# A change to a kernel

A Trainium2 kernel in raw Bass. Each change is traced through the code before it is run; then its result is given, and at the end why.

## The inputs

From the reference program:

~~~python
kernel_name = 'mk_seq_postln_d1_jaxref_r4_80aa3b'
~~~

The reference program's inputs, by name, type and shape:

~~~text
L0_attn_x: float32 [8, 512, 256]
L0_attn_ln1_w: float32 [256]
L0_attn_ln1_b: float32 [256]
L0_attn_Wqk: float32 [64, 256]
L0_attn_bqk: float32 [64]
L0_attn_Wv: float32 [512, 256]
L0_attn_bv: float32 [512]
L0_attn_Wg: float32 [512, 256]
L0_attn_bg: float32 [512]
L0_attn_Wo: float32 [256, 512]
L0_attn_bo: float32 [256]
L0_attn_ln2_w: float32 [256]
L0_attn_ln2_b: float32 [256]
L0_attn_gamma: float32 [4, 64]
L0_attn_beta: float32 [4, 64]
L0_attn_pos_emb: float32 [65]
L0_ffn_Wfc_s: float32 [256, 1024]
L0_ffn_bfc_s: float32 [1024]
L0_ffn_Wproj_s: float32 [1024, 256]
L0_ffn_bproj_s: float32 [256]
L0_ffn_Wr: float32 [256, 8]
L0_ffn_Wfc: float32 [8, 256, 1024]
L0_ffn_bfc: float32 [8, 1024]
L0_ffn_Wproj: float32 [8, 1024, 256]
L0_ffn_bproj: float32 [8, 256]
~~~

## The kernel

This version passes the check below. Parts that the changes do not touch are left out, as marked.

~~~python
from contextlib import ExitStack
import numpy as np
import concourse.bass as bass
from concourse import mybir
F32 = mybir.dt.float32
F32R = mybir.dt.float32r
BF16 = mybir.dt.bfloat16
I32 = mybir.dt.int32
U32 = mybir.dt.uint32
ALU = mybir.AluOpType
ACT = mybir.ActivationFunctionType
AX = mybir.AxisListType.X
P = 128
B, T, D = 8, 512, 256
N = B * T
QK = 64
E = 512
G = 64
MAX_REL = 32
HID = 1024
NE = 8
KD = D // P
KE = E // P
KH = HID // P
TT = T // P
NT = N // P
S = 512
ST = S // P
HS = S // 2
HT = HS // P
SHARED = N // S
FIRST = SHARED - 3
BIG, SMALL, ONES = 12, 8, 7
ROUTED = BIG + SMALL
COLS = BIG * ST + SMALL * HT + ONES
assert BIG % 2 == 0 and SMALL % 2 == 0 and COLS == (2 * N - NE) // P + NE
BLOCKS = ROUTED + ONES
ROW = D + 2
EPS = 1e-5
LO = 32
BR = LO + 1
RSQRT_SEED = float(0x5F3759DF)
BQK, GQ, GK, BQ, BK, L1W, L1B, BG = 0, 2, 4, 6, 8, 10, 12, 14
NVEC = 18
def is_int(n):
    return isinstance(n, int)
def size(r, small):
    return HT if (r >= BIG if is_int(r) else small) else ST
def tiles(r, small):
    if r >= BIG if is_int(r) else small:
        return BIG * (ST - HT) + r * HT
    return r * ST
def tile_of_one(o):
    return BIG * ST + SMALL * HT + o
def need(engine, sem, n):
    if not is_int(n) or n > 0:
        engine.wait_ge(sem, n)
class Links:
    def __init__(self, engine, sem):
        self.engine, self.sem, self.base, self.k, self.loop = engine, sem, 0, 0, None
    def __call__(self, instruction):
        self.k += 1
        instruction.then_inc(self.sem, 1)
        self.engine.wait_ge(self.sem, self.base + self.k)
    def total(self):
        return self.base + self.k
    def at(self, base):
        self.base, self.k = base, 0
    def enter(self, step, first, per_step):
        if not self.loop:
            self.loop = (self.total(), per_step)
        self.at(self.loop[0] + (step - first) * per_step)
    def leave(self):
        assert self.k == self.loop[1], (self.k, self.loop)
    def end(self, steps):
        self.at(self.loop[0] + steps * self.loop[1])
        self.loop = None
def rsqrt(nc, link, y, half, v, tmp):
    link(nc.vector.tensor_single_scalar(half, v.bitcast(I32), 1, ALU.logical_shift_right))
    link(nc.vector.tensor_scalar(y.bitcast(I32), half, -1.0, RSQRT_SEED, ALU.mult, ALU.add))
    for _ in range(3):
        link(nc.vector.tensor_tensor(tmp, y, y, ALU.mult))
        link(nc.vector.scalar_tensor_tensor(tmp, tmp, -0.5, v, ALU.mult, ALU.mult))
        link(nc.vector.scalar_tensor_tensor(y, tmp, 1.5, y, ALU.add, ALU.mult))
def root_refined(nc, link, y, root, v, tmp):
    link(nc.vector.reciprocal(y, root))
    link(nc.vector.tensor_tensor(tmp, y, y, ALU.mult))
    link(nc.vector.scalar_tensor_tensor(tmp, tmp, -0.5, v, ALU.mult, ALU.mult))
    link(nc.vector.scalar_tensor_tensor(y, tmp, 1.5, y, ALU.add, ALU.mult))
# ... lines 90 to 102 left out
def build(nc, a, out):
    ctx = ExitStack()
    def sem(name):
        return ctx.enter_context(nc.semaphore(name))
    XHL = nc.dram_tensor("x1_parts", (B, P, 2 * KD * T), F32, kind="Internal").ap()
    X1D = nc.dram_tensor("x1_rows", (N, ROW), F32, kind="Internal").ap()
    RES = nc.dram_tensor("residual_sums", (N + S, D), F32, kind="Internal").ap()
    BOTH = nc.dram_tensor("output_biases", (NE, D), F32, kind="Internal").ap()
    with ctx:
        keep = lambda n, s, t: ctx.enter_context(nc.sbuf_tensor("k_" + n, s, t))
# ... lines 113 to 116 left out
        SHW = 1 - FIRST % 2
# ... lines 118 to 125 left out
        bank = [ctx.enter_context(nc.psum_tensor(f"bank{i}", [P, 512], F32)) for i in range(8)]
        attention(nc, a, locals())
        experts(nc, a, out, locals())
def attention(nc, a, shared):
# ... lines 130 to 135 left out
    with ExitStack() as ctx:
        sb = lambda n, s, t=F32: ctx.enter_context(nc.sbuf_tensor("s_" + n, s, t))
        sem = lambda n: ctx.enter_context(nc.semaphore(n))
# ... lines 139 to 148 left out
        WR = P - 32
# ... lines 150 to 209 left out
        CONSTS = 5
        def stages(b):
            is_main, ahead = (not is_int(b) or b < B), (not is_int(b) or b < B - 1)
            return is_main, ahead, not is_int(b) or 1 <= b <= B, not is_int(b) or 2 <= b <= B + 1
        SETS, ROWS = (6, B + 2), 32
        def steps(engine, step, last_in_loop=B - 1, end=B + 2):
            for b in range(3):
                step(b)
            with engine.Fori(3, last_in_loop) as b:
                step(b)
            for b in range(last_in_loop, end):
                step(b)
        def rows_of(c):
            lo = c % (P // ROWS) * ROWS
            return slice(lo, lo + 2 * NE)
        def bidx(ap, b):
            return ap[bass.ds(b, 1)].rearrange("b p t d -> (b p) t d")
# ... lines 227 to 232 left out
            def load(done, *pairs):
                for dst, src in pairs:
                    sp.dma_start(dst, src).then_inc(done, 16)
# ... lines 236 to 250 left out
            def first_parts(n):
                done, dst = (((g_mm, 4 * B), (xTh[:, :, :], xTl[:, :, :])), ((o_mm, 2 * B), (uh[:, 0:KD, :], uh[:, KD:, :])))[n]
                sp.wait_ge(*done)
                sp.wait_ge(sh_st, 32 * (B - 2))
                for q in range(2):
                    sp.dma_start(dst[q].bitcast(F32), XHL[n].rearrange("p (q k n) -> q p k n", q=2, k=KD)[q]).then_inc(ld_xT[n], 16)
# ... lines 257 to 268 left out
                def queries_moved():
                    sp.wait_ge(lql_rd, b + 1)
                    sp.dma_start(lq[0:QK, :].bitcast(F32), qkr[QK:P, 1, :]).then_inc(lq_rd, 16)
# ... lines 272 to 321 left out
            def weights_hi(n):
                act.wait_ge(ld_w[n], 16)
                copy(weights[n][0][:], raws[n]).then_inc(wh_rd, 1)
            def x_transposed(b, chunks=range(KD)):
                for c in chunks:
                    act.wait_ge(xT_mm, 2 * b + c + 1)
                    nc.scalar.activation(xT[:, c, :], bank[(7, 0)[c]][:, :], ACT.Identity, scale=vec[:, L1W + c:L1W + c + 1],
                                         bias=vec[:, L1B + c:L1B + c + 1]).then_inc(xT_ev, 1)
                for c in chunks:
                    act.wait_ge(xT_ev, 1 if is_int(b) and b == 0 else 2 * b + c)
                    copy(xTh[:, c, :], xT[:, c, :]).then_inc(xTh_rd, 1)
            def normed(o, i, k, done, tiles=range(TT)):
                for t in tiles:
                    last = nc.scalar.activation(o[:, t, :], i[:, t, :], ACT.Identity, scale=rs[:, k + t:k + t + 1],
                                                bias=shift[:, k + t:k + t + 1])
                last.then_inc(done, 1)
            def expert_chunk(j):
                act.wait_ge(fc_mm, j + 1)
                need(act, hl_rd, j - 1)
                nc.scalar.activation(e_h[j % 2], bank[j % 2][:, :], ACT.Gelu_apprx_tanh, bias=bfc[SHW][:, j:j + 1]).then_inc(h_ev, 1)
                act.wait_ge(h_ev, j + 1)
                need(act, pj_mm, j - 3)
                copy(e_hh[j % 4], e_h[j % 2]).then_inc(hh_rd, 1)
            def beside(*chunks):
                for j in chunks:
                    expert_chunk(j)
# ... lines 348 to 350 left out
                def queries():
                    act.wait_ge(heads_rd, 2 * b + 2)
                    copy(lq[QK:P, :], heads[QK:P, 0, :]).then_inc(lqh_rd, 1)
                def keys():
                    act.wait_ge(kT_mm, b + 1)
                    copy(kT[:, :, :].rearrange("p t (o n) -> p t o n", o=2),
                         bank[4][:, :].rearrange("p (t o n) -> p t o n", t=TT, o=2)[:, :, 1:2, :].to_broadcast([P, TT, 2, QK])).then_inc(kT_ev, 1)
# ... lines 358 to 377 left out
                def ahead_normed():
                    act.wait_ge(scale_rd, b + 2)
                    act.wait_ge(xT_mm, 2 * b + 2)
                    normed(xn, x_in, 0, xn_ready)
# ... lines 382 to 456 left out
            def norm(o, i, k):
                return nc.vector.tensor_scalar(o, i, mean[:, k:k + 1], rs[:, k:k + 1], ALU.subtract, ALU.mult)
            def rstd(lo, hi):
                moments(nc, link, st[:, lo:hi, :], mean[:, lo:hi], var[:, lo:hi], tmp[:, lo:hi])
                rsqrt(nc, link, rs[:, lo:hi], half[:, lo:hi], var[:, lo:hi], tmp[:, lo:hi])
            def stats(tiles, k, wait=None):
                for t, ap in enumerate(tiles):
                    if wait:
                        wait(t)
                    last = nc.vector.bn_stats(st[:, k + t, :], ap)
                link(last)
            def shifts(lo, hi):
                stt(shift[:, lo:hi], mean[:, lo:hi], -1.0, rs[:, lo:hi], ALU.mult, ALU.mult).then_inc(scale_rd, 1)
            def xT_rest(b):
                for c in range(KD):
                    dve.wait_ge(xTh_rd, 2 * b + c + 1)
                    tt(xTl[:, c, :], xT[:, c, :], xTh[:, c, :].bitcast(F32), ALU.subtract).then_inc(xTl_rd, 1)
            def bias_rows(dst, src):
                link(nc.vector.tensor_copy(dst, src))
                tt(dst[LO:BR], src[LO:BR], dst[LO:BR].bitcast(F32), ALU.subtract).then_inc(tab_rd, 1)
            def beside(*chunks):
                for j in chunks:
                    dve.wait_ge(hh_rd, j + 1)
                    tt(e_hl[j % 4], e_h[j % 2], e_hh[j % 4].bitcast(F32), ALU.subtract).then_inc(hl_rd, 1)
# ... lines 481 to 503 left out
                def x1_rest():
                    for k in range(KD):
                        dve.wait_ge(x1h_rd, 2 * c + k + 1)
                        tt(x1l[:, k, :], x1T[:, k, :], x1h[:, k, :].bitcast(F32), ALU.subtract).then_inc(x1l_rd, 1)
# ... lines 508 to 518 left out
                def query_low():
                    dve.wait_ge(lqh_rd, b + 1)
                    tt(qkr[QK:P, 1, :], heads[QK:P, 0, :], lq[QK:P, :].bitcast(F32), ALU.subtract).then_inc(lql_rd, 1)
# ... lines 522 to 570 left out
                def rest(m):
                    dve.wait_ge(uh_rd, 4 * b + m + 1)
                    tt(ul[:, m, :], u[:, m, :], uh[:, m, :].bitcast(F32), ALU.subtract).then_inc(ul_rd, 1)
# ... lines 574 to 593 left out
            def weights_lo(n):
                dve.wait_ge(wh_rd, n + 1)
                tt(weights[n][1][:], raws[n], weights[n][0][:].bitcast(F32), ALU.subtract).then_inc(wl_rd, 1)
# ... lines 597 to 639 left out
            def three(o, wh, wl, xh, xl, start, stop):
                mm(o, wh, xl, start=start, stop=False)
                mm(o, wl, xh, start=False, stop=False)
                return mm(o, wh, xh, start=False, stop=stop)
            def transposes(src, banks, done):
                for c in range(KD):
                    for t in range(TT):
                        last = tr(bank[banks[c]][:, t * P:(t + 1) * P], src[:, t, c * P:(c + 1) * P], ident[:, :])
                    last.then_inc(done, 1)
# ... lines 649 to 668 left out
            def beside(*chunks):
                for j in chunks:
                    fc(j)
                    if j >= 2:
                        proj(j - 2)
# ... lines 674 to 830 left out
                        last_i = mm(bank[7][:, :], parts, x1l[:, k, :], start=False, stop=k == KD - 1)
                    last_i.then_inc(lt_mm, 1)
                if at(B):
                    beside(4, 5)
            def idle_products(n):
                for _ in range(n):
                    last = mm(bank[6][:, 0:D], bo2[:, 0:P], bo2[:, :], start=True, stop=True)
                last.then_inc(warm, 1)
            pe.wait_ge(zeroed, 2)
            idle_products(40)
            pe.wait_ge(ld_v0, 32)
            pe.wait_ge(xn_ready, 1)
            pe.wait_ge(xn_rest, TT // 2)
            transposes(xn, (7, 0), xT_mm)
            idle_products(8)
            for b in range(B + 3):
                step(b)
STEP_LINKS, BLOCK_LINKS, SMALL_LINKS = 33, 10, 6
def experts(nc, a, out, shared):
    ident, logits = (shared[k] for k in ("ident", "logits"))
    wstage, wfc1, wpj1, bfc = (shared[k] for k in ("wstage", "wfc1", "wpj1", "bfc"))
    xTh, xTl, uh, ld_xT = (shared[k] for k in ("xTh", "xTl", "uh", "ld_xT"))
    fc_mm, h_ev, hh_rd, hl_rd, pj_mm, bank = (shared[k] for k in ("fc_mm", "h_ev", "hh_rd", "hl_rd", "pj_mm", "bank"))
    XHL, X1D, RES, BOTH = (shared[k] for k in ("XHL", "X1D", "RES", "BOTH"))
    with ExitStack() as ctx:
        sb = lambda n, s, t=F32: ctx.enter_context(nc.sbuf_tensor("s_" + n, s, t))
        sem = lambda n: ctx.enter_context(nc.semaphore(n))
        SHW = shared["SHW"]
        wfc = [[sb(f"wfc0{p}", [P, KD, HID], F32R) for p in "hl"]]
        wpj = [[sb(f"wpj0{p}", [P, KH, D], F32R) for p in "hl"]]
        wfc.insert(SHW, wfc1)
        wpj.insert(SHW, wpj1)
        acc = sb("acc", [P, NT, D])
        HELD = B // 2
        w_one = acc[:, HELD * ST:, :].rearrange("p t d -> p (t d)").rearrange("p (c n) -> p c n", c=2)
        fc_one, pj_one = w_one[:, 0, :].rearrange("p (k n) -> p k n", k=KD), w_one[:, 1, :].rearrange("p (k n) -> p k n", k=KH)
        pick = acc[:, HELD * ST:, :].rearrange("p t d -> p (t d)").bitcast(BF16).rearrange("p (i n) -> p i n", n=P)
        until_map = sb("until_map", [P, 2 * NT * COLS])
        codes = until_map[:, :].bitcast(BF16).rearrange("p (i n) -> p i n", n=2 * COLS)
        xh, xl = [xTh, uh[:, 0:KD, :]], [xTl, uh[:, KD:, :]]
        xb = [sb(f"xb{i}", [P, ST, ROW]) for i in range(2)]
        RING = 4
        h = [sb(f"h{i}", [P, S]) for i in range(2)]
        hh = [sb(f"hh{i}", [P, S], F32R) for i in range(RING)]
        hl = [sb(f"hl{i}", [P, S], F32R) for i in range(RING)]
        y = sb("y", [P, ST, D])
        gated_bias = sb("gated_bias", [P, ST, D])
        bias_b = [sb(f"bias_b{i}", [P, D]) for i in range(2)]
        xb_one = sb("xb_one", [P, ROW])
        h_one, x_one = (until_map[:, lo * P:(lo + k) * P].rearrange("p (k n) -> p k n", n=P) for lo, k in ((0, KH), (KH, KD)))
        y_one, gated_one, bias_one = (until_map[:, HID + k * D:HID + k * D + D] for k in (1, 2, 3))
        bfc_one, gate_one, step_one = sb("bfc_one", [P, KH]), sb("gate_one", [P, 1]), sb("step_one", [P, 1])
        dest = sb("dest", [P, COLS], I32)
        token = sb("token", [P, COLS], I32)
        second, empty, code, found = (sb(n, [P, COLS]) for n in ("second", "empty", "code", "found"))
        gate = [sb(f"gate{i}", [P, ST]) for i in range(2)]
        step_gate = sb("step_gate", [P, ST])
        gates2 = sb("gates2", [P, NT, 2])
        slot_map = sb("slot_map", [P, 2 * COLS])
        total_of = [acc[:, b * TT:(b + 1) * TT, :].rearrange("p t d -> p (t d)") for b in range(B)]
        own_row = sb("own_row", [P, NT], I32)
        rt = [y[:, i, :].rearrange("p (e t) -> p e t", e=NE) for i in range(4)]
        choice = [xb[0][:, i, 0:NE * NT].rearrange("p (e t) -> p e t", e=NE) for i in range(2)]
        both = sb("both", [P, NE * NT], BF16)
        cnt = sb("cnt", [P, 8, NT])
        small_t = sb("small", [P, max(NE * MOST, BIG * NE)])
        n_big, n_small, n_one, start_big, start_small, start_one = (sb(n, [P, NE]) for n in (
            "n_big", "n_small", "n_one", "start_big", "start_small", "start_one"))
        units_i, odd_i = sb("units_i", [P, NE], I32), sb("odd_i", [P, NE], I32)
        odd, all_odd = sb("odd", [P, NE]), sb("all_odd", [P, 1])
        from_small, from_one, to_big, to_small, to_one = (sb(n, [P, NE]) for n in ("from_small", "from_one", "to_big", "to_small", "to_one"))
        slot, slot_p, slot_c = (sb(n, [P, 2, NT]) for n in ("slot", "slot_p", "slot_c"))
        slot_i = sb("slot_i", [P, 2, NT], I32)
        owner_f = sb("owner_f", [P, BLOCKS])
        owner = sb("owner", [P, BLOCKS], I32)
        cst = sb("cst", [P, a["route"].shape[1]])
        tri = sb("tri", [P, 2, P])
        trib = sb("trib", [P, 2, P], BF16)
        st = sb("mst", [P, NT, 6])
        var, tmp = (sb(n, [P, 3 * TT]) for n in ("mvar", "mtmp"))
        half = sb("mhalf", [P, 3 * TT], I32)
        mean, rs = sb("mmean", [P, NT]), sb("mrs", [P, NT])
        root = sb("mroot", [P, TT])
        last_var, root_rd = sem("last_variances_ready"), sem("last_roots_ready")
        fcb, yb = [bank[i] for i in (0, 1, 4, 5)], [bank[2:4], bank[6:8]]
        ld_tri = sem("masks_loaded")
        ld_c, gates_rd, gates_st = sem("route_consts_loaded"), sem("gates_ready"), sem("gates_stored")
        ld_w = [sem(f"expert_{n}_loaded") for n in ("fc", "pj")]
        ld_b, ld_xb, ld_y = [sem(f"expert_biases_loaded{i}") for i in range(2)], sem("slots_loaded"), [sem(f"results_loaded{i}") for i in range(B)]
        whi_rd = [sem(f"expert_{n}_hi_ready") for n in ("fc", "pj")]
        w_rd = [sem(f"expert_{n}_split") for n in ("fc", "pj")]
        ld_ob, ob_rd, ob_st = sem("output_biases_loaded"), sem("output_biases_added"), sem("output_biases_stored")
        ld_one, ld_one_b, ld_one_x = [sem(f"one_{n}_loaded") for n in ("fc", "pj")], sem("one_biases_loaded"), sem("one_slots_loaded")
        one_t, one_x, one_f, one_h, one_y = (sem(f"one_{n}") for n in ("transposed", "x_ready", "fc_product", "h_ready", "proj_product"))
        one_gate, one_bias, one_ev, one_out = (sem(f"one_{n}") for n in ("gate_ready", "bias_ready", "y_evacuated", "scattered"))
        one_own = sem("vector_own_one")
        t_mm, xh_rd, xl_rd = sem("slots_transposed"), sem("slots_hi_ready"), sem("slots_lo_ready")
        y_ev, y_out, gb_rd = sem("y_evacuated"), sem("results_scattered"), sem("gated_bias_ready")
        cum_rd, tri_rd, st_rd = sem("counts_read"), sem("masks_ready"), sem("statistics_ready")
        meta_rd = sem("slots_meta_ready")
        acc_rd = sem("acc_ready")
        e_rd, both_rd, cum_mm, own_rd = sem("exp_ready"), sem("choices_ready"), sem("counts_product"), sem("owners_ready")
        d_rd = sem("logits_shifted")
        hot_rd, map_mm, map_rd = sem("one_hots_ready"), sem("slot_map_product"), sem("slot_map_ready")
        row_rd, map_ev = sem("row_numbers_ready"), sem("slot_map_evacuated")
        dve_own = sem("vector_own2")
        o_rd, o_out = sem("out_ready"), sem("out_stored")
        row_no_rd, front_out = sem("own_rows_ready"), sem("front_results_added")
        last_rd, last_mm = [sem(f"last_rows_ready{h}") for h in range(2)], sem("last_products")
        block = ctx.enter_context(nc.Block())
        gate_view = X1D[:, D:].rearrange("(t p) w -> p t w", p=P)
        res_view = RES[0:N, :].rearrange("(b t p) d -> b p t d", b=B, p=P)
        out_view = out.rearrange("(b t p) d -> b p t d", b=B, p=P)
        PLAIN = [("fc", j) for j in range(KH)]
        FIRST_T = PLAIN[0:6] + [("T", 0), ("T", 1)] + PLAIN[6:8]
        LATE = range(FIRST + ROUTED, SHARED + ROUTED)
        WITH_T = PLAIN[0:4] + [("T", 0)] + PLAIN[4:6] + [("T", 1)] + PLAIN[6:8]
        ONE_T = PLAIN[0:2] + [("t", 0)] + PLAIN[2:3] + [("F", 0)] + PLAIN[3:4] + [("F", 1), ("T", 0)] + PLAIN[4:5] + [("Y", 0)] + PLAIN[5:6] + [
            ("T", 1)] + PLAIN[6:8]
        ONE_IN = [1, 3, 5, 7, 9, BIG - 2, BIG - 1]
        assert len(ONE_IN) == ONES
        def one_of(r):
            return ONE_IN.index(r) if r in ONE_IN else None
        def side(r):
            return (r + FIRST) % 2
        def uses(r, i):
            return (r - side(i)) * 16
        def buffer(n, i, r):
            return i if r is not None else side(ROUTED) if late(n) else SHW
        def late(n):
            return is_int(n) and n in LATE
        def act_splits(r, small):
            return BIG < r <= ROUTED if is_int(r) else small
        PIECES = [("statistics", (0, 1)), ("statistics", (2,)), ("rstd", (0, 1, 2)), ("statistics", (3, 4)), ("statistics", (5,)),
                  ("rstd", (3, 4, 5)), ("statistics", (6,)), ("rstd", (6,)), ("statistics", (7,)), ("rstd", (7,))]
        AFTER = [(1, 2), (1, 3), (1, 4), (1, 6), (1, 7), (2, 0), (2, 3), (2, 4)]
        SUMS = {(LATE[0] + n, j): piece for (n, j), piece in zip(AFTER, PIECES)}
        NORMS = {(LATE[0] + n, j): b for b, (n, j) in enumerate([(1, 5), (1, 7), (2, 1), (2, 3), (2, 5), (2, 7)])}
        assert len(LATE) == 3 and FIRST == 5 and len(SUMS) == len(PIECES) - 2
        HOT = 2 * NT // KH
        BY_POOL = [(1, j) for j in range(1, KH)] + [(2, j) for j in range(6)]
        def order(blocks_fn, engine):
            for n in range(1, FIRST - 1):
                blocks_fn(n, n % 2, PLAIN, 0)
            blocks_fn(FIRST - 1, (FIRST - 1) % 2, FIRST_T, 0, r_next=0)
            single = lambda r: blocks_fn(r + FIRST, side(r), ONE_T if one_of(r) is not None else WITH_T if r < ROUTED - 1 else PLAIN,
                                         2 * (1 - r % 2), r=r, r_next=r + 1, one=one_of(r))
            for r in (0, 1):
                single(r)
            with engine.Fori(0, (BIG - 4) // 2) as m:
                for i in range(2):
                    r = m * 2 + 2 + i
                    blocks_fn(r + FIRST, side(i), ONE_T if i else WITH_T, 2 * (1 - i), r=r, r_next=r + 1, one=m + 1 if i else None)
            for r in (BIG - 2, BIG - 1, BIG):
                single(r)
            with engine.Fori(0, (SMALL - 2) // 2) as m:
                for i in range(2):
                    r = m * 2 + BIG + 1 + i
                    blocks_fn(r + FIRST, side(i + 1), WITH_T, 2 * i, r=r, r_next=r + 1, small=True)
            single(ROUTED - 1)
            for n in LATE:
                blocks_fn(n, n % 2, PLAIN, 0)
        @block.sync
        def _(sp):
            def parts(n, i):
                src = XHL[bass.ds(n, 1)].rearrange("b p (q n) -> (b p) q n", q=2)
                for q, dst in enumerate((xh, xl)):
                    sp.dma_start(dst[i][:, :, :].bitcast(F32).rearrange("p k n -> p (k n)"), src[:, q, :]).then_inc(ld_xT[i], 16)
            sp.dma_start(cst[:, :], a["route"]).then_inc(ld_c, 16)
            sp.dma_start(tri[:, :, :], a["tri"]).then_inc(ld_tri, 16)
            sp.dma_start(gated_bias[0:NE, 0, :], a["bproj"][0:NE, 0, :]).then_inc(ld_ob, 16)
            sp.dma_start(gated_bias[0:NE, 1, :], a["bproj"][NE][0:1, :].to_broadcast([NE, D])).then_inc(ld_ob, 16)
            for n in range(2, FIRST):
                sp.wait_ge(fc_mm, (n - 1) * KH)
                parts(n, n % 2)
                if n == 2:
                    sp.wait_ge(gates_rd, 1)
                    sp.dma_start(gate_view, gates2[:, :, :]).then_inc(gates_st, 16)
                    sp.wait_ge(ob_rd, 1)
                    sp.dma_start(BOTH, gated_bias[0:NE, 0, :]).then_inc(ob_st, 16)
            sp.wait_ge(own_rd, 1)
            sp.wait_ge(ob_st, 16)
            def expert(r, i, small=False):
                e = sp.value_load(owner[0:1, bass.ds(r, 1)], min_val=0, max_val=NE - 1)
                w = a["wall"][bass.ds(e, 1)].rearrange("e p a n -> (e p) a n")
                for c in range(2):
                    need(sp, w_rd[c], r * 4)
                    sp.dma_start(wstage[:, c, :], w[:, c, :]).then_inc(ld_w[c], 16)
                sp.wait_ge(h_ev, (r + FIRST - 1) * KH)
                sp.dma_start(bfc[i][:, :], a["bfc"][bass.ds(e, 1)].rearrange("e p n -> (e p) n")).then_inc(ld_b[i], 16)
                need(sp, gb_rd, tiles(r - 1, small))
                sp.dma_start(bias_b[i][:, :], BOTH[bass.ds(e, 1)].to_broadcast([P, D])
                             ).then_inc(ld_b[i], 16)
            def expert_of_one(o):
                e = sp.value_load(owner[0:1, bass.ds(o + ROUTED, 1)], min_val=0, max_val=NE - 1)
                w = a["wall"][bass.ds(e, 1)].rearrange("e p a n -> (e p) a n")
                need(sp, one_f, o * 2)
                sp.dma_start(w_one[:, 0, :], w[:, 0, :]).then_inc(ld_one[0], 16)
                need(sp, one_y, o)
                sp.dma_start(w_one[:, 1, :], w[:, 1, :]).then_inc(ld_one[1], 16)
                need(sp, one_h, o * KH)
                sp.dma_start(bfc_one[:, :], a["bfc"][bass.ds(e, 1)].rearrange("e p n -> (e p) n")).then_inc(ld_one_b, 16)
                need(sp, one_bias, o)
                sp.dma_start(bias_one[:, :], BOTH[bass.ds(e, 1)].to_broadcast([P, D])
                             ).then_inc(ld_one_b, 16)
            expert(0, side(0))
            expert(1, side(1))
            sp.wait_ge(map_mm, 1)
            expert_of_one(0)
            with sp.Fori(0, (BIG - 4) // 2) as m:
                for i in range(2):
                    expert(m * 2 + 2 + i, side(i))
                expert_of_one(m + 1)
            for r in (BIG - 2, BIG - 1):
                expert(r, side(r))
                expert_of_one(one_of(r))
            expert(BIG, side(BIG))
            with sp.Fori(0, (SMALL - 2) // 2) as m:
                for i in range(2):
                    expert(m * 2 + BIG + 1 + i, side(i + 1), True)
            expert(ROUTED - 1, side(ROUTED - 1))
            for c in range(2):
                sp.wait_ge(w_rd[c], ROUTED * 4)
                sp.dma_start(wstage[:, c, :], a["wall"][NE][:, c, :]).then_inc(ld_w[c], 16)
            sp.wait_ge(h_ev, LATE[0] * KH - KH)
            w = side(ROUTED)
            sp.dma_start(bfc[w][:, :], a["bfc"][NE]).then_inc(ld_b[w], 16)
            def totals(*batches):
                for b in batches:
                    sp.dma_start(total_of[b].rearrange("p (t d) -> p t d", t=TT), res_view[b]).then_inc(ld_y[b], 16)
            for n in LATE:
                if n == LATE[2]:
                    sp.wait_ge(y_out, 16 * (BIG * ST + SMALL * HT))
                    sp.wait_ge(one_out, 16 * ONES)
                    totals(5, 0, 1, 2)
                sp.wait_ge(fc_mm, (n - 1) * KH)
                parts(n - ROUTED, n % 2)
            totals(3, 4, 6, 7)
            for h in range(2):
                half = slice(h * TT // 2, (h + 1) * TT // 2)
                sp.wait_ge(last_rd[h], TT // 2)
                sp.dma_start(out_view[B - 1][:, half, :], acc[:, (B - 1) * TT:, :][:, half, :]).then_inc(o_out, 16)
            sp.wait_ge(o_out, 16 * (B + 1))
        @block.gpsimd
        def _(pool):
            def gather(r, i):
                need(pool, ld_xb, tiles(r, False) * 16)
                need(pool, t_mm, (r - 1) * 2)
                need(pool, meta_rd, r - 1)
                for t in range(size(r, False)):
                    at = tiles(r, False) + t
                    pool.indirect_dma_start(xb[i][:, t, :], None, X1D, bass.IndirectOffsetOnAxis(token[:, at:at + 1].bitcast(U32), 0),
                                            bounds_check=N - 1).then_inc(ld_xb, 16)
            def scatter(r, i):
                need(pool, y_out, tiles(r, False) * 16)
                need(pool, one_out, sum(at <= r for at in ONE_IN) * 16)
                for t in range(size(r, False)):
                    at = tiles(r, False) + t
                    pool.wait_ge(y_ev, at + 1)
                    pool.indirect_dma_start(RES, bass.IndirectOffsetOnAxis(dest[:, at:at + 1].bitcast(U32), 0), y[:, t, :], None,
                                            bounds_check=N + S - 1, compute_op=ALU.add).then_inc(y_out, 16)
            def gather_one(o):
                need(pool, one_t, o)
                need(pool, one_gate, o)
                at = tile_of_one(o)
                pool.indirect_dma_start(xb_one[:, :], None, X1D, bass.IndirectOffsetOnAxis(token[:, at:at + 1].bitcast(U32), 0),
                                        bounds_check=N - 1).then_inc(ld_one_x, 16)
            def scatter_one(o):
                pool.wait_ge(y_out, tiles(ONE_IN[o], False) * 16)
                need(pool, one_out, o * 16)
                pool.wait_ge(one_ev, o + 1)
                at = tile_of_one(o)
                pool.indirect_dma_start(RES, bass.IndirectOffsetOnAxis(dest[:, at:at + 1].bitcast(U32), 0), y_one[:, :], None,
                                        bounds_check=N + S - 1, compute_op=ALU.add).then_inc(one_out, 16)
            def front_result(n):
                pool.wait_ge(row_no_rd, 1)
                for t in range(ST):
                    at = n * ST + t
                    pool.wait_ge(acc_rd, at + 1)
                    pool.indirect_dma_start(RES, bass.IndirectOffsetOnAxis(own_row[:, at:at + 1].bitcast(U32), 0), acc[:, at % (HELD * ST), :], None,
                                            bounds_check=N + S - 1, compute_op=ALU.add).then_inc(front_out, 16)
            for n, j in BY_POOL:
                pool.wait_ge(hh_rd, n * KH + j + 1)
                pool.wait_ge(hl_rd, n * KH + j)
# ... lines 1115 to 1137 left out
            def bias_rows_gated(r, i, small=False):
                act.wait_ge(meta_rd, r + 1)
                need(act, y_ev, tiles(r, small))
                for t in range(size(r, small)):
                    nc.scalar.activation(gated_bias[:, t, :], bias_b[i][:, :], ACT.Copy, scale=gate[i][:, t:t + 1]).then_inc(gb_rd, 1)
            def weights_hi(r, i, piece):
                c, q = piece // 4, piece % 4
                n = KD * HID // 4
                act.wait_ge(ld_w[c], r * 16 + 16)
                act.wait_ge((fc_mm, pj_mm)[c], (r + FIRST - 1) * KH)
                w = (wfc, wpj)[c][i][0][:].rearrange("p k n -> p (k n)")
                nc.scalar.activation(w[:, q * n:(q + 1) * n], wstage[:, c, q * n:(q + 1) * n], ACT.Copy).then_inc(whi_rd[c], 1)
            def shared_result(n, i):
                act.wait_ge(pj_mm, (n + 1) * KH)
                need(act, front_out, (n + 1 - HELD) * ST * 16)
                for t in range(ST):
                    nc.scalar.activation(acc[:, n % HELD * ST + t, :], yb[i][t // 2][:, t % 2 * D:t % 2 * D + D], ACT.Copy).then_inc(acc_rd, 1)
            def row_numbers(g):
                act.wait_ge(hot_rd, g + 1)
                rows = codes[:, g * HOT:(g + 1) * HOT, COLS:]
                nc.scalar.activation(rows, rows, ACT.Copy, scale=cst[:, ROW_NO:ROW_NO + 1]).then_inc(row_rd, 1)
            def slot_map_out():
                act.wait_ge(map_mm, 1)
                nc.scalar.activation(slot_map[:, :], bank[2][:, 0:2 * COLS], ACT.Copy).then_inc(map_ev, 1)
# ... lines 1162 to 1164 left out
            def one_x_ready(o, b):
                act.wait_ge(one_t, o + 1)
                need(act, one_f, o * 2)
                nc.scalar.activation(x_one[:, :, :].rearrange("p k n -> p (k n)"), b[:, 0:KD * P], ACT.Copy).then_inc(one_x, 1)
# ... lines 1169 to 1215 left out
            def normed(b):
                act.wait_ge(st_rd, [b in rows_ for kind, rows_ in PIECES if kind == "rstd"].index(True) + 1)
                for t in range(TT):
                    at = b * TT + t
                    nc.scalar.activation(acc[:, at, :], total_of[b][:, t * D:(t + 1) * D],
                                         ACT.Identity, scale=rs[:, at:at + 1], bias=mean[:, at:at + 1]).then_inc(o_rd, 1)
                act.wait_ge(o_rd, b * TT + TT)
                act.dma_start(out_view[b], acc[:, b * TT:(b + 1) * TT, :]).then_inc(o_out, 16)
# ... lines 1224 to 1239 left out
        def _(dve):
# ... lines 1241 to 1245 left out
            def shifted_logits():
                by_token = rt[2][:, :, :].rearrange("p e t -> p (e t)").rearrange("p (t e) -> p t e", e=NE)
                link(tt(by_token, logits[:, :, 0:NE], logits[:, :, NE:], ALU.add))
                link(red(cnt[:, 0, :], by_token, AX, ALU.max))
                tt(rt[0][:, :, :], by_token.rearrange("p t e -> p e t"), per_expert(cnt[:, 0, :]), ALU.subtract).then_inc(d_rd, 1)
            def probabilities():
                dve.wait_ge(e_rd, 1)
                link(red(cnt[:, 1, :], over_experts(rt[1][:, :, :]), AX, ALU.add))
                link(nc.vector.reciprocal(cnt[:, 1, :], cnt[:, 1, :]))
                link(tt(rt[0][:, :, :], rt[1][:, :, :], per_expert(cnt[:, 1, :]), ALU.mult))
# ... lines 1256 to 1289 left out
                def first_of(first, n):
                    link(tt(over, n.rearrange("p (e k) -> p e k", e=1).to_broadcast([P, NE, NE]), before, ALU.mult))
                    link(red(first, over, AX, ALU.add))
                def at_most(n, first, limit):
                    link(tt(n, n, first, ALU.add))
                    ts(n, n, float(limit), None, ALU.min)
                    link(ts(first, first, float(limit), None, ALU.min))
                    link(tt(n, n, first, ALU.subtract))
# ... lines 1298 to 1312 left out
                def first_of(first, n):
                    link(tt(over, n.rearrange("p (e k) -> p e k", e=1).to_broadcast([P, NE, NE]), before, ALU.mult))
                    link(red(first, over, AX, ALU.add))
# ... lines 1316 to 1337 left out
                tt(rt[3][:, :, :], rt[3][:, :, :], per_token(to_one[:, :]), ALU.mult)
                link(tt(rt[2][:, :, :], rt[2][:, :, :], per_token(to_big[:, :]), ALU.add))
                link(tt(rt[1][:, :, :], rt[1][:, :, :], rt[3][:, :, :], ALU.add))
                link(tt(rt[2][:, :, :], rt[2][:, :, :], rt[1][:, :, :], ALU.add))
            def slots():
                for k in range(2):
                    link(tt(rt[k][:, :, :], choice[k][:, :, :], rt[2][:, :, :], ALU.mult))
                for k in range(2):
                    last = red(slot[:, k, :], over_experts(rt[k][:, :, :]), AX, ALU.add)
                link(last)
                link(nc.vector.tensor_copy(slot_i[:, :, :], slot[:, :, :]))
                link(nc.vector.tensor_single_scalar(slot_i[:, :, :], slot_i[:, :, :], P - 1, ALU.bitwise_and))
                link(nc.vector.tensor_copy(slot_p[:, :, :], slot_i[:, :, :]))
                link(tt(slot_c[:, :, :], slot[:, :, :], slot_p[:, :, :], ALU.subtract))
            def one_hots(j):
                at = slice(j * HOT, (j + 1) * HOT)
                flat = lambda ap: ap.rearrange("p k t -> p (k t)")[:, at]
                row_of = lambda lo, n: cst[:, lo:lo + n].rearrange("p (o n) -> p o n", o=1).to_broadcast([P, HOT, n])
                each = lambda ap, n: ap.rearrange("p (t o) -> p t o", o=1).to_broadcast([P, HOT, n])
                signed, row = codes[:, at, 0:COLS], codes[:, at, COLS:]
                tt(pick[:, at, :], row_of(IOTA, P), each(flat(slot_p[:, :, :]), P), ALU.is_equal)
                link(tt(row, row_of(IOTA + P, COLS), each(flat(slot_c[:, :, :]), COLS), ALU.is_equal))
                tt(signed, row, each(cst[:, CODE:CODE + 2 * NT][:, at], COLS), ALU.mult).then_inc(hot_rd, 1)
            def slots_of_blocks():
                dve.wait_ge(map_ev, 1)
                signed, row = slot_map[:, 0:COLS], slot_map[:, COLS:2 * COLS]
                ts(second[:, :], signed, 0.0, None, ALU.is_lt)
                ts(empty[:, :], signed, 0.0, None, ALU.is_equal)
                link(stt(code[:, :], signed, -1.0, signed, ALU.mult, ALU.max))
                link(stt(found[:, :], code[:, :], float(P), row, ALU.mult, ALU.add))
                ts(token[:, :], found[:, :], -float(P + 1), 0.0, ALU.add, ALU.max)
                link(tt(code[:, :], empty[:, :], cst[:, SPARE:SPARE + COLS], ALU.mult))
                stt(dest[:, :], found[:, :], -float(P + 1), code[:, :], ALU.add, ALU.add).then_inc(map_rd, 1)
            def owners():
                for lo, n, first in ((0, BIG, start_big), (BIG, SMALL, start_small), (ROUTED, ONES, start_one)):
                    cmp = small_t[:, 0:n * NE].rearrange("p (r e) -> p r e", e=NE)
                    link(tt(cmp, cst[:, BLOCK:BLOCK + n].rearrange("p (r k) -> p r k", k=1).to_broadcast([P, n, NE]),
                            first[:, :].rearrange("p (r k) -> p r k", r=1).to_broadcast([P, n, NE]), ALU.is_ge))
                    link(red(owner_f[:, lo:lo + n], cmp, AX, ALU.add))
                ts(owner[:, :], owner_f[:, :], -1.0, None, ALU.add).then_inc(own_rd, 1)
            def split_piece(r, i, piece, small):
                c, q = piece // 4, piece % 4
                n = KD * HID // 4
                if q == 0:
                    dve.wait_ge(ld_w[c], r * 16 + 16)
                    dve.wait_ge((fc_mm, pj_mm)[c], (r + FIRST - 1) * KH)
                w = [p[:].rearrange("p k n -> p (k n)")[:, q * n:(q + 1) * n] for p in (wfc, wpj)[c][i]]
                src = wstage[:, c, q * n:(q + 1) * n]
                if act_splits(r, small) and piece % 2:
                    dve.wait_ge(whi_rd[c], (r - BIG - 1) * 2 + q // 2 + 1)
                else:
                    link(nc.vector.tensor_copy(w[0], src))
                tt(w[1], src, w[0].bitcast(F32), ALU.subtract).then_inc(w_rd[c], 1)
            def slots_meta(r, i, small):
                nt = size(r, small)
                if not late(r + FIRST):
                    dve.wait_ge(ld_xb, (tiles(r, small) + nt) * 16)
                    need(dve, y_ev, tiles(r - 1, small))
                    first, other = xb[i][:, 0:nt, D], xb[i][:, 0:nt, D + 1]
                    is_second = second[:, bass.ds(tiles(r, small), nt)]
                    link(tt(step_gate[:, 0:nt], other, first, ALU.subtract))
                    link(tt(step_gate[:, 0:nt], step_gate[:, 0:nt], is_second, ALU.mult))
                    tt(gate[i][:, 0:nt], step_gate[:, 0:nt], first, ALU.add).then_inc(meta_rd, 1)
            def triangle():
                dve.wait_ge(ld_tri, 16)
                nc.vector.tensor_copy(trib[:, :, :], tri[:, :, :]).then_inc(tri_rd, 1)
            def masks():
                dve.wait_ge(ld_ob, 32)
                tt(gated_bias[0:NE, 0, :], gated_bias[0:NE, 0, :], gated_bias[0:NE, 1, :], ALU.add).then_inc(ob_rd, 1)
                nc.vector.tensor_copy(own_row[:, :], cst[:, TOK:TOK + NT]).then_inc(row_no_rd, 1)
            beside = {(1, 0): lambda: choose(0), (1, 1): lambda: choose(1), (1, 2): lambda: (triangle(), gates(), masks()),
                      (1, 4): counts, (1, 5): starts, (1, 6): lambda: (small_starts(), slots_in_blocks()), (1, 7): slots, (2, 0): lambda: one_hots(0), **{(2, j + 4): lambda j=j: one_hots(j) for j in range(1, 4)},
                      (3, 0): lambda: one_hots(4), (3, 1): owners, **{(3, j - 3): lambda j=j: one_hots(j) for j in range(5, KH)},
                      (4, 0): slots_of_blocks}
            def y_results(r, i, small=False):
                dve.wait_ge(pj_mm, (r + FIRST + 1) * KH)
                dve.wait_ge(gb_rd, tiles(r, small) + size(r, small))
                need(dve, y_out, tiles(r, small) * 16)
                for t in range(size(r, small)):
                    stt(y[:, t, :], yb[i][t // 2][:, t % 2 * D:t % 2 * D + D], gate[i][:, t:t + 1], gated_bias[:, t, :],
                        ALU.mult, ALU.add).then_inc(y_ev, 1)
            def shared_result(n, i):
                dve.wait_ge(pj_mm, (n + 1) * KH)
                dve.wait_ge(ld_y[n - ROUTED], 16)
                for t in range(ST):
                    tok = acc[:, (n - ROUTED) * ST + t, :]
                    shared_y = yb[i][t // 2][:, t % 2 * D:t % 2 * D + D]
                    tt(tok, shared_y, tok, ALU.add).then_inc(acc_rd, 1)
            def total(piece, batch_rows):
                for b in batch_rows:
                    if piece == "statistics":
                        if b < FIRST:
                            dve.wait_ge(ld_y[b], 16)
                        else:
                            dve.wait_ge(acc_rd, b * TT + TT)
                        for t in range(TT):
                            last = nc.vector.bn_stats(st[:, b * TT + t, :], total_of[b][:, t * D:(t + 1) * D])
                if piece == "statistics":
                    link(last)
                if piece == "rstd":
                    b, n = batch_rows[0], len(batch_rows) * TT
                    at, now = slice(0, n), slice(b * TT, b * TT + n)
                    if b == B - 1:
                        moments(nc, link, st[:, now, :], mean[:, now], var[:, at], tmp[:, at], last_var)
                        dve.wait_ge(root_rd, 2)
                        root_refined(nc, link, rs[:, now], root[:, :], var[:, at], tmp[:, at])
                    else:
                        moments(nc, link, st[:, now, :], mean[:, now], var[:, at], tmp[:, at])
                        rsqrt(nc, link, rs[:, now], half[:, at], var[:, at], tmp[:, at])
                    stt(mean[:, now], mean[:, now], -1.0, rs[:, now], ALU.mult, ALU.mult).then_inc(st_rd, 1)
            def gate_of_one(o):
                dve.wait_ge(ld_one_x, o * 16 + 16)
                need(dve, one_bias, o)
                first, other = xb_one[:, D:D + 1], xb_one[:, D + 1:D + 2]
                is_second = second[:, bass.ds(tile_of_one(o), 1)]
                link_one.at(o * 2)
                link_one(tt(step_one[:, :], other, first, ALU.subtract))
                link_one(tt(step_one[:, :], step_one[:, :], is_second, ALU.mult))
                tt(gate_one[:, :], step_one[:, :], first, ALU.add).then_inc(one_gate, 1)
            def result_of_one(o, b):
                dve.wait_ge(one_y, o + 1)
                dve.wait_ge(one_bias, o + 1)
                need(dve, one_out, o * 16)
                stt(y_one[:, :], b[:, 0:D], gate_one[:, 0:1], gated_one[:, :], ALU.mult, ALU.add).then_inc(one_ev, 1)
            def tokens(n, i, plan, bank0, r=None, r_next=None, small=False, one=None):
                for k, (kind, j) in enumerate(plan):
                    cols = slice(0, P * (ST if r is None else size(r, small)))
                    if kind == "t":
                        gate_of_one(one)
                    if kind == "Y":
                        result_of_one(one, fcb[(bank0 + k) % 4])
                    if kind in ("t", "F", "Y"):
                        continue
                    if kind == "T":
                        cols = slice(0, size(r_next, small) * P)
                        dve.wait_ge(xh_rd, r_next * 2 + j + 1)
                        tt(xl[1 - i][:, j, cols], fcb[(bank0 + k) % 4][:, cols], xh[1 - i][:, j, cols].bitcast(F32), ALU.subtract).then_inc(xl_rd, 1)
                        continue
                    if not (is_int(n) and (n, j) in BY_POOL):
                        dve.wait_ge(hh_rd, n * KH + j + 1)
                        if is_int(n) and (n, j - 1) == BY_POOL[-1]:
                            dve.wait_ge(hl_rd, n * KH + j)
                        tt(hl[j % RING][:, cols], h[j % 2][:, cols], hh[j % RING][:, cols].bitcast(F32), ALU.subtract).then_inc(hl_rd, 1)
                    if is_int(n) and n == 1 and (n, j) in beside:
                        beside[n, j]()
                    if j == 1 and late(n) and n > LATE[0]:
                        shared_result(n - 1, 1 - i)
                    if j == 1 and r is not None and not (is_int(r) and r == 0):
                        y_results(r - 1, 1 - i, small)
                    if j == 1 and is_int(n) and n == LATE[0]:
                        y_results(ROUTED - 1, 1 - i)
                    if is_int(n) and n >= 2 and (n, j) in beside:
                        beside[n, j]()
                    if is_int(n) and (n, j) in SUMS:
                        total(*SUMS[n, j])
                    if r_next is not None:
                        split_piece(r_next, 1 - i, j, small)
                if r_next is not None:
                    slots_meta(r_next, 1 - i, small)
            def counted(n, *args, small=False, **kw):
                if is_int(n):
                    if link.loop:
                        link.end(loops.pop(0))
                    tokens(n, *args, small=small, **kw)
                else:
                    link.enter(n, FIRST + (BIG + 1 if small else 2), SMALL_LINKS if small else BLOCK_LINKS)
                    tokens(n, *args, small=small, **kw)
                    link.leave()
            loops = [BIG - 4, SMALL - 2]
            link_one = Links(dve, one_own)
            shifted_logits()
            probabilities()
            dve.wait_ge(ld_c, 16)
            order(counted, dve)
            dve.wait_ge(ld_y[B - 1], 16)
            at = (B - 1) * TT
            def statistics_of(t):
                dve.wait_ge(acc_rd, at + t + 1)
                return nc.vector.bn_stats(st[:, at + t, :], acc[:, at + t, :])
            for t in range(ST):
                dve.wait_ge(last_mm, t // 2 + 1)
                shared_y = yb[LATE[-1] % 2][t // 2][:, t % 2 * D:t % 2 * D + D]
                tt(acc[:, at + t, :], shared_y, acc[:, at + t, :], ALU.add).then_inc(acc_rd, 1)
                if t:
                    statistics_of(t - 1)
            link(statistics_of(ST - 1))
            total(*PIECES[-1])
            dve.wait_ge(st_rd, [kind for kind, rows_ in PIECES].count("rstd"))
            for t in range(at, at + TT // 2):
                ts(acc[:, t, :], acc[:, t, :], rs[:, t:t + 1], mean[:, t:t + 1],
                   ALU.mult, ALU.add).then_inc(last_rd[0], 1)
        @block.tensor
        def _(pe):
            mm = nc.tensor.matmul
            def project(n, i, j, r, small):
                w = buffer(n, i, r)
                pe.wait_ge(hl_rd, n * KH + j + 1)
                if j == 0:
                    if r is not None or late(n):
                        pe.wait_ge(w_rd[1], ((ROUTED if late(n) else r) + 1) * 4)
                    if late(n) and n < LATE[0] + 2:
                        pe.wait_ge(y_ev, tiles(n - FIRST - 1, False))
                    elif late(n):
                        pe.wait_ge(acc_rd, (n - 1 - ROUTED) * ST)
                    elif r is None or (is_int(r) and r < 2):
                        need(pe, acc_rd, (n - 1) * ST)
                    else:
                        pe.wait_ge(y_ev, tiles(r - 1, small))
                    if is_int(n) and n == 2:
                        pe.wait_ge(cum_rd, 1)
                    if is_int(n) and n == 4:
                        pe.wait_ge(map_ev, 1)
                for t in range(ST if r is None else size(r, small)):
                    o = yb[i][t // 2][:, t % 2 * D:t % 2 * D + D]
                    cols = slice(t * P, (t + 1) * P)
                    hs = (hh[j % RING], hl[j % RING], hh[j % RING])
                    for p, ws in enumerate((1, 0, 0)):
                        last = mm(o, hs[p][:, cols], wpj[w][ws][:, j, :], start=j == 0 and p == 0 and t % 2 == 0,
                                  stop=j == KH - 1 and p == 2, skip_group_check=True)
                last.then_inc(pj_mm, 1)
            map_after = {(3, 2): range(3), (3, 3): (3,), (3, 4): (4,), (3, 6): (5,), (3, 7): (6, 7)}
            def slots_of_one(o, kind, j, b):
                if kind == "t":
                    pe.wait_ge(ld_one_x, o * 16 + 16)
                    for c in range(KD):
                        last = nc.tensor.transpose(b[:, c * P:(c + 1) * P], xb_one[:, c * P:(c + 1) * P], ident[:, :])
                    last.then_inc(one_t, 1)
                if kind == "F":
                    if j == 0:
                        pe.wait_ge(one_x, o + 1)
                        pe.wait_ge(ld_one[0], o * 16 + 16)
                    for c in range(KH // 2):
                        rows = slice((j * (KH // 2) + c) * P, (j * (KH // 2) + c + 1) * P)
                        for q in range(KD):
                            last = mm(b[:, c * P:(c + 1) * P], fc_one[:, q, rows], x_one[:, q, :], start=q == 0, stop=q == KD - 1)
                    last.then_inc(one_f, 1)
                if kind == "Y":
                    pe.wait_ge(one_h, o * KH + KH)
                    pe.wait_ge(ld_one[1], o * 16 + 16)
                    for c in range(KH):
                        last = mm(b[:, 0:D], h_one[:, c, :], pj_one[:, c, :], start=c == 0, stop=c == KH - 1)
                    last.then_inc(one_y, 1)
            def tokens(n, i, plan, bank0, r=None, r_next=None, small=False, one=None):
                w = buffer(n, i, r)
                before = PLAIN if r is None else FIRST_T if is_int(r) and r == 0 else WITH_T
                for k, (kind, j) in enumerate(plan):
                    if k >= 4:
                        okind, oj = plan[k - 4]
                        if okind == "fc":
                            pe.wait_ge(h_ev, n * KH + oj + 1)
                        elif okind == "t":
                            pe.wait_ge(one_x, one + 1)
                        elif okind == "F":
                            pe.wait_ge(one_h, one * KH + (oj + 1) * (KH // 2))
                        elif okind == "Y":
                            pe.wait_ge(one_ev, one + 1)
                        else:
                            pe.wait_ge(xl_rd, r_next * 2 + oj + 1)
                    else:
                        okind, oj = before[k - 4]
                        if okind == "fc":
                            pe.wait_ge(h_ev, (n - 1) * KH + oj + 1)
                        else:
                            pe.wait_ge(xl_rd, r * 2 + oj + 1)
                    b = fcb[(bank0 + k) % 4]
                    if kind in ("t", "F", "Y"):
                        slots_of_one(one, kind, j, b)
                        continue
                    if kind == "T":
                        if j == 0:
                            pe.wait_ge(ld_xb, (tiles(r_next, small) + size(r_next, small)) * 16)
                        for t in range(size(r_next, small)):
                            last = nc.tensor.transpose(b[:, t * P:(t + 1) * P], xb[1 - i][:, t, j * P:(j + 1) * P], ident[:, :])
                        last.then_inc(t_mm, 1)
                        continue
                    if j == 0:
                        if r is None:
                            pe.wait_ge(ld_xT[i], ((n - ROUTED if late(n) else n) - i) * 16 + 32)
                        if late(n):
                            pe.wait_ge(w_rd[0], (ROUTED + 1) * 4)
                        if r is not None:
# ... lines 1619 to 1667 left out
KEY = 0
MOST = N // P
FULL = KEY + NE
BEFORE = FULL + MOST
BLOCK = BEFORE + NE * NE
TOK = BLOCK + BIG
IOTA = TOK + NT
SPARE = IOTA + P + COLS
ROW_NO = SPARE + COLS
CODE = ROW_NO + 1
GO_ON = CODE + 2 * NT
LAST = GO_ON + NE * NT
# ... lines 1680 to 1702 left out
def layout(i):
    f = {k: np.asarray(v) for k, v in i.items()}
    A, F = "L0_attn_", "L0_ffn_"
# ... lines 1706 to 1708 left out
    g, be, bqk = f[A + "gamma"], f[A + "beta"], f[A + "bqk"]
# ... lines 1710 to 1724 left out
    return {"x": f[A + "x"].reshape(N, D), "vec": vec, "wqk": wqk, "wv": chunks(f[A + "Wv"].T), "wg": chunks(f[A + "Wg"].T),
            "wo": chunks(f[A + "Wo"].T), "rows": rows, "ext": np.tile(ext, G),
            "ln2": np.repeat(np.stack([f[A + "ln2_w"], f[A + "ln2_b"]])[None], P, 0), "wr": chunks(f[F + "Wr"]),
            "wall": wall, "bfc": bfc, "bproj": bproj}
def kernel(**inputs):
# ... lines 1730 to 1733 left out
    aps = {k: nc.dram_tensor(k, v.shape, mybir.dt.from_np(v.dtype), kind="ExternalInput").ap() for k, v in arrays.items()}
    out = nc.dram_tensor("out", (N, D), F32, kind="ExternalOutput").ap()
# ... lines 1736 to 1739 left out
~~~

## The check

Each version is built for the chip and then run in the instruction-level simulator with its race detector on. The run must end, and the outputs must be finite and agree with the reference within bounds. A version can fail by a data race, a semaphore race, a deadlock, NaN or inf, wrong values, a read of memory that it has not written, or a refusal by the build. The simulator fills memory that was never written with NaN and refuses most reads of bytes that still belong to an earlier tile. The race detector takes semaphore waits and drains, with what follows from them, as order. Queue order serves between TensorE's matmuls and transposes, except in the row-tile case below; on another engine it does not order a compute instruction's write after an earlier compute instruction's read, whatever the distance. It also counts as data races, when nothing orders them, two engines on one PSUM bank and 32-partition quadrant, reads included; two matmuls from different row tiles of one tiling mode into one bank and quadrant; and two Pool instructions in which different Q7 cores both read or both write the same 16 partitions, the cores being counted from each operand's start partition. A wait on an engine's compute instruction covers its earlier compute instructions. Most reads of SBUF or PSUM bytes last written under another tensor's name are refused, padding included.

## Change 1, to the kernel above

~~~diff
--- before.py
+++ after.py
@@ -968,7 +968,7 @@
         NORMS = {(LATE[0] + n, j): b for b, (n, j) in enumerate([(1, 5), (1, 7), (2, 1), (2, 3), (2, 5), (2, 7)])}
         assert len(LATE) == 3 and FIRST == 5 and len(SUMS) == len(PIECES) - 2
         HOT = 2 * NT // KH
-        BY_POOL = [(1, j) for j in range(1, KH)] + [(2, j) for j in range(6)]
+        BY_POOL = [(1, j) for j in range(1, KH)] + [(2, j) for j in range(KH)]
         def order(blocks_fn, engine):
             for n in range(1, FIRST - 1):
                 blocks_fn(n, n % 2, PLAIN, 0)
@@ -1475,7 +1475,7 @@
                         continue
                     if not (is_int(n) and (n, j) in BY_POOL):
                         dve.wait_ge(hh_rd, n * KH + j + 1)
-                        if is_int(n) and (n, j - 1) == BY_POOL[-1]:
+                        if is_int(n) and n * KH + j - 1 == BY_POOL[-1][0] * KH + BY_POOL[-1][1]:
                             dve.wait_ge(hl_rd, n * KH + j)
                         tt(hl[j % RING][:, cols], h[j % 2][:, cols], hh[j % RING][:, cols].bitcast(F32), ALU.subtract).then_inc(hl_rd, 1)
                     if is_int(n) and n == 1 and (n, j) in beside:
~~~

### Trace

1. The diff, by hunk.
 - Hunk 1: `BY_POOL` gains (2,6) and (2,7), so it ends at (2,7). This touches the Pool loop over `BY_POOL` and the DVE test `(n, j) in BY_POOL`, with buffers `h`, `hh`, `hl` and semaphores `hh_rd`, `hl_rd`.
 - Hunk 2: the DVE handover test becomes `n * KH + j - 1 == BY_POOL[-1][0] * KH + BY_POOL[-1][1]`, which guards `dve.wait_ge(hl_rd, n * KH + j)`.

2. Numbers: KH = 1024/128 = 8. Chunk number c = 8n + j. The Pool list runs from c = 9 through c = 15 (n = 1), then 16 to 23 (n = 2), with no gap. DVE keeps c = 8, and resumes at c = 24, which is (3,0).

3. Handover to Pool. DVE at (1,0) increments `hl_rd` to 9. Pool's first trip waits `pool.wait_ge(hl_rd, n * KH + j)` = 9. Middle trip (2,5): hh_rd ≥ 22, hl_rd ≥ 21. New trips: (2,6) waits hh_rd ≥ 23 and hl_rd ≥ 22; (2,7) waits 24 and 23. Each Pool increment follows the completion of the previous one, so no two are unordered.

4. Handover back to DVE. Would the old test have missed the row boundary? At (3,0) it would compare (3,-1) with (2,7) and fail. The new test gives 24 + 0 - 1 = 23 against 2*8 + 7 = 23, so it fires, with `hl_rd` ≥ 24. That is exactly the count after Pool's last increment. At (3,1) it gives 24, no match, and DVE counts on alone. `order` reaches n = 3 from a Python `range`, so `is_int(n)` holds. The linear test equals no other DVE chunk, so no spurious or early wait appears.

5. Ring reuse. (2,6) writes `hl[2]`, last read by the projection of c = 18; (2,7) writes `hl[3]`, last read for c = 19. The attention version of ACT shows `need(act, pj_mm, j - 3)` before the `hh` copy, so `hh_rd` carries the projection of chunk c-4. The experts' form, in ACT's `tokens`, is left out. The DVE write that stood here had only `dve.wait_ge(hh_rd, n * KH + j + 1)` plus the `hl_rd` wait; Pool waits on the same `hh_rd` value, so the same order reaches it.

6. Does ACT overwrite `h[0]` or `h[1]` while Pool reads them? The printed attention form waits `hl_rd` at chunk count j-1, meaning the split of chunk j-2 is finished. That count does not depend on which engine incremented. For c = 24 it needs the split of 22, now Pool's. DVE's own write to `hl[0]` at c = 24 follows Pool's write at c = 20 through `hl_rd` ≥ 24.

7. Pool legality. `h`, `hh`, `hl` are SBUF tensors, so no PSUM is touched. The op in the loop is in the left-out lines 1115 onward; it serves the same slots for (2,2) and (2,3). Across Pool instructions the Trainium skill (GPSIMD reference) warns that consecutive instructions are no barrier between cores; the `hl_rd` wait of each trip is a completion wait, which supplies that order.

8. DVE loses its waits at (2,6) and (2,7). What ran behind them? `beside` has (2,6): `one_hots(2)` and (2,7): `one_hots(3)`. They write `pick[:, at, :]` and `codes[:, at, ...]` at disjoint slices of 8 and read `slot_p`, `slot_c`, `cst`. `slots` ends with linked writes, and `link_one`-type state is not involved. `one_hots(0)` already writes another slice at (2,0). ACT's `row_numbers` waits `hot_rd` g+1 for its own slice. Nothing written there depends on hh_rd 23 or 24.

9. Link counts. `tokens` does not pass the subtract through `link`, so `link` totals are unchanged before the loops, and `link.leave` asserts concern only looped blocks.

10. Cycle? DVE at (3,0) waits Pool's c = 23; Pool needs hh 24 from ACT, which precedes the hh 25 DVE waits for anyway. If ACT waits for `hot_rd` 3 or 4 in between, DVE reaches those one-hots without any chunk wait. PE's project for c = 23 waits `hl_rd` 24, supplied by Pool. Pool's later gathers, scatters and `front_result` start two chunks later; `shared_result` first needs `front_out` = 64 at n = 4, after c = 23, so Pool is free by then. The exact Pool sequence after the loop is left out.

11. `hl_rd` totals per chunk stay one each, so every later threshold is preserved.

12. Weighing: no fault was found in the printed lines. The riskiest access is DVE's write and increment at (3,0) after Pool's (2,7), closed by `dve.wait_ge(hl_rd, n * KH + j)` = 24 under the linear test. The forecast is a pass.

Verdict before the run: it passes the check (chance of passing: 92 in 100).

### Result

The version passed the check.

## Why change 1 passed

A near version failed with a semaphore race:

~~~text
SemaphoreRace: DVE (I-6490) increments semaphore 105:hl_ready from 24 to 25 and is not ordered after PE (I-8127)'s wait for it >= 24, which can be met by Pool (I-4269) (incremented it to 24) and also by this update: on hardware the wait may pass after either.
~~~

From that version to this one:

~~~diff
--- before.py
+++ after.py
@@ -1476,5 +1476,5 @@
                     if not (is_int(n) and (n, j) in BY_POOL):
                         dve.wait_ge(hh_rd, n * KH + j + 1)
-                        if is_int(n) and (n, j - 1) == BY_POOL[-1]:
+                        if is_int(n) and n * KH + j - 1 == BY_POOL[-1][0] * KH + BY_POOL[-1][1]:
                             dve.wait_ge(hl_rd, n * KH + j)
                         tt(hl[j % RING][:, cols], h[j % 2][:, cols], hh[j % RING][:, cols].bitcast(F32), ALU.subtract).then_inc(hl_rd, 1)
~~~

The place most likely to break is the handover of `hl_rd` from Pool back to DVE, which moves from inside block 2 to a block boundary. With `BY_POOL` ending at (2,7), Pool raises `hl_rd` to 24 (2*8 + 7 + 1). The next DVE split is (3,0), which raises it to 25. PE's `project` for (2,7) waits `pe.wait_ge(hl_rd, n * KH + j + 1)` = 24 before it reads `hl[3]`.

In the near version the test `(n, j - 1) == BY_POOL[-1]` compares (3,-1) with (2,7), so the DVE wait is never emitted. The remaining `hh_rd` wait of 25 orders DVE after ACT, not after Pool's last split. The message says exactly this: PE's wait for 24 "can be met by Pool" and also by DVE's update.

The linear test gives 24 + 0 - 1 = 23 = 2*8 + 7, so DVE waits for `hl_rd` ≥ 24 before its subtract. Its increment therefore follows Pool's completed one. The deciding rule is the check's: an increment that a wait did not count, and that could also meet it, must be ordered after that wait or after the increments that the wait counted. The check's text only lists a semaphore race as a failure; what counts as one comes from the message. No run on a chip is shown.

The trace in hindsight. The forecast was right. Step 4 decided it: it worked out that the old test would compare (3,-1) with (2,7), and that the new one matches at 23 and waits for 24. Step 10 adds that PE's wait for 24 is supplied by Pool. The trace does not spell out that, without the DVE wait, DVE's increment could meet that PE wait; the near run does. Steps 5 and 6 rested on the attention form of the ACT waits, since the experts' form, in ACT's `tokens`, is left out. Step 7 took Pool's operation, and step 10 its later order, from left-out lines. The pass settles those doubts for the simulator only.

To carry over. When a range of work shared by two engines on one counting semaphore is extended to a block boundary, evaluate the handover test at the first item of the next block, and check that the resuming engine's increment is still ordered after the other engine's last increment, or after each wait that it could otherwise meet.
